# A change to a kernel

A Trainium2 kernel in raw Bass. Each change is traced through the code before it is run; then its result is given, and at the end why.

## The inputs

From the reference program:

~~~python
kernel_name = 'mk_flamingo_gated_d4_seqx_r4_42fd64'
~~~

The reference program's inputs, by name, type and shape:

~~~text
x: float32 [2, 1024, 256]
ctx_768: float32 [2, 77, 192]
mask_BxS2_bk0: bool [2, 77]
g_xattn: float32 [4]
g_ffn: float32 [4]
L0_xattn_ln1_g: float32 [256]
L0_xattn_ln1_b: float32 [256]
L0_xattn_ln2_g: float32 [192]
L0_xattn_ln2_b: float32 [192]
L0_xattn_Wq: float32 [256, 256]
L0_xattn_bq: float32 [256]
L0_xattn_Wk: float32 [192, 256]
L0_xattn_bk: float32 [256]
L0_xattn_Wv: float32 [192, 256]
L0_xattn_bv: float32 [256]
L0_xattn_Wo: float32 [256, 256]
L0_xattn_bo: float32 [256]
L0_ffn_gate_w: float32 [8, 256]
L0_ffn_gate_bias: float32 [8]
L0_ffn_Wu: float32 [8, 1024, 256]
L0_ffn_bu: float32 [8, 1024]
L0_ffn_Wd: float32 [8, 256, 1024]
L0_ffn_bd: float32 [8, 256]
L0_ffn_sWu: float32 [1024, 256]
L0_ffn_sbu: float32 [1024]
L0_ffn_sWd: float32 [256, 1024]
L0_ffn_sbd: float32 [256]
L1_xattn_ln_x_g: float32 [192]
L1_xattn_ln_x_b: float32 [192]
L1_xattn_ln_l_g: float32 [256]
L1_xattn_ln_l_b: float32 [256]
L1_xattn_qn_g: float32 [64]
L1_xattn_kn_g: float32 [64]
L1_xattn_Wq: float32 [256, 256]
L1_xattn_Wkv: float32 [512, 192]
L1_xattn_Wlkv: float32 [512, 256]
L1_xattn_Wo: float32 [256, 256]
L1_xattn_bo: float32 [256]
L1_ffn_gate_w: float32 [8, 256]
L1_ffn_gate_b: float32 [8]
L1_ffn_expert_w: float32 [8, 256, 256]
L1_ffn_expert_b: float32 [8, 256]
L2_xattn_Wq: float32 [256, 256]
L2_xattn_bq: float32 [256]
L2_xattn_Wk: float32 [192, 256]
L2_xattn_bk: float32 [256]
L2_xattn_Wv: float32 [192, 256]
L2_xattn_bv: float32 [256]
L2_xattn_Wo: float32 [256, 256]
L2_xattn_bo: float32 [256]
L2_xattn_ln_gamma: float32 [256]
L2_xattn_ln_beta: float32 [256]
L2_ffn_Wg: float32 [256, 1024]
L2_ffn_bg: float32 [1024]
L2_ffn_Wu: float32 [256, 1024]
L2_ffn_bu: float32 [1024]
L2_ffn_Wd: float32 [1024, 256]
L2_ffn_bd: float32 [256]
L2_ffn_Wq: float32 [256, 512]
L2_ffn_keys: float32 [4, 64, 2, 64]
L2_ffn_down_embed: float32 [1024, 256]
L2_ffn_up_embed: float32 [1024, 256]
L3_xattn_Wq: float32 [256, 512]
L3_xattn_Wk: float32 [192, 512]
L3_xattn_Wv: float32 [192, 512]
L3_xattn_Wo: float32 [512, 256]
L3_xattn_bo: float32 [256]
L3_ffn_W1: float32 [8, 256, 1024]
L3_ffn_b1: float32 [8, 1024]
L3_ffn_W2: float32 [8, 1024, 256]
L3_ffn_b2: float32 [8, 256]
L3_ffn_Wr: float32 [256, 8]
L3_ffn_br: float32 [8]
~~~

## The kernel

This version passes the check below. Parts that the changes do not touch are left out, as marked.

~~~python
import concourse.bass as bass
from concourse import mybir
from concourse.alu_op_type import AluOpType as ALU
from contextlib import ExitStack
F32 = mybir.dt.float32
F32R = mybir.dt.float32r
U32 = mybir.dt.uint32
U8 = mybir.dt.uint8
ACT = mybir.ActivationFunctionType
X_AXIS = mybir.AxisListType.X
P = 128
B, S, D = 2, 1024, 256
KC, DC = 77, 192
TILES = B * S // P
TPB = S // P
CT = 4
CHUNKS = TILES // CT
CPB = CHUNKS // B
CTOK = CT * P
KD = D // P
EXPERTS = 8
SBUF_BYTES = 212800
BANK = 512
FLT_MAX = 3.4028234663852886e38
LN_EPS = 1e-5
WB = 1024
HALF = 512
MLP_PARTS = 4
L0_HALVES = (EXPERTS + 1) * 2
L3_HALVES = EXPERTS * 2
BLOCKS = (["a0", "a1", "a1k"] + [f"f1_{i}" for i in range(4)] + ["a2"]
          + [f"m2u_{i}" for i in range(MLP_PARTS)] + ["m2d_0", "m2d_1", "pq", "pd_0", "pd_1", "a3q", "a3o"]
          + [f"f{k}{way}_{i}" for k, n in ((0, L0_HALVES), (3, L3_HALVES)) for i in range(n) for way in "ud"])
COLS = {}
# ... lines 35 to 40 left out
NCOLS = _n
ROWS = ["bo0", "bo1", "bd2", "bo3", "gamma2", "beta2", "bq2", "bo2"]
GATED_ROWS = {"bo0": 0, "bo1": 1, "bd2": 6, "bo3": 3, "gamma2": 2, "beta2": 2}
class Hold:
    def __init__(self, it, free):
        self.it, self.free, self.done, self.over = it, free, None, False
    def until(self, *counts):
        assert not self.over, "a buffer is used after it was handed on"
        self.done = list(counts)
class Ring:
    def __init__(self, buffers):
        self.held, self.turn = [Hold(b, []) for b in buffers], 0
        for h in self.held:
            h.done = []
    def take(self):
        i = self.turn % len(self.held)
        was = self.held[i]
        assert was.done is not None, f"{was.it} is handed on before its holder has said when it is done"
        was.over = True
        self.held[i] = Hold(was.it, was.done)
        self.turn += 1
        return self.held[i]
class Job:
    def __init__(self, kind, phases, tile=0, c=0, b=0, layer=0, key=0, item=0, h=0, name="", gain=None, second=False,
                 big=False, whole=False, final=False, plain=False):
        self.kind, self.phases, self.tile, self.c, self.b, self.layer, self.key = kind, phases, tile, c, b, layer, key
        self.item, self.h, self.name, self.gain, self.second = item, h, name, gain, second
        self.big, self.whole, self.final, self.plain = big, whole, final, plain
class Signals:
    def __init__(self, semaphore):
        self.semaphore, self.sems, self.counts = semaphore, {}, {}
    def raised(self, name, by=1):
        if name not in self.counts or self.counts[name] >= 2000:
            n = sum(k[0] == name for k in self.sems)
            self.sems[name, n] = self.semaphore(f"{name}_{n}")
            self.sems[name, -1] = self.sems[name, n]
            self.counts[name] = 0
        self.counts[name] += by
        return (self.sems[name, -1], self.counts[name])
class Steps:
    def __init__(self, signals, name):
        self.signals, self.name, self.at = signals, name, None
    def next(self):
        self.at = self.signals.raised(self.name)
        return (self.at[0], 1)
def along(ap, axis, n):
    u = ap.unsqueeze(axis)
    shape = list(u.shape)
    shape[axis] = n
    return u.to_broadcast(shape)
def tiles_of(c):
    return range(c * CT, (c + 1) * CT)
def chunks_of(b):
    return range(b * CPB, (b + 1) * CPB)
def timeline():
    slots = {}
    def put(slot, rank, job, phase):
        slots.setdefault(slot, []).append((rank, len(slots.get(slot, [])), job, phase))
    def small(job, at, offsets=None):
        for p in range(job.phases):
            put(at + (offsets[p] if offsets else p), 1, job, p)
        return at + (offsets[-1] if offsets else job.phases - 1) + 1
    def weights(name, at, hi_at, whole=False):
        job = Job("weight", 3, name=name, whole=whole)
        return small(job, at, [0, max(0, hi_at - at), max(0, hi_at - at)])
    def expert(layer, b, e, at, pace=1.0):
        n = EXPERTS + (1 if layer == 0 else 0)
        plain = (layer, b) in ((0, 1), (3, 0))
        def slot(step):
            return at + int(step * pace + 4) - 4
# ... lines 111 to 125 left out
    def experts(layer, b, at, first, last, pace=1.0):
        for e in range(first, last):
            expert(layer, b, e, at + int((e - first) * 16 * pace), pace)
        return at + int((last - first) * 16 * pace)
    def tokens(key, c, at, gain=None, second=False, offsets=None):
        return small(Job("tokens", 4 if second else 3, key=key, c=c, gain=gain, second=second), at, offsets)
    def attend(layer, b, at, pace, aside=False):
        n = {0: 7, 3: 7}[layer]
        ready, end = None, at
        for i, c in enumerate(chunks_of(b)):
            for k, t in enumerate(tiles_of(c)):
                done = small(Job("attention", n, layer=layer, tile=t, b=b), at + int((i * CT + k) * pace))
            s = tokens(2 * layer + 1, c, max(done, end - 2), offsets=[0, 2, 5] if aside else None)
            ready = s if ready is None else ready
            end = small(Job("router", 4, layer=layer, key=2 * layer + 1, c=c), s + (1 if aside else 0),
                        [0, 1, 4, 6] if aside else [0, 1, 3, 5])
        return ready, end
# ... lines 143 to 259 left out
def build_program(nc, A):
    ctx = ExitStack()
    with ctx:
        place = [(nc.sbuf_usable_end - SBUF_BYTES + 63) // 64 * 64]
        def sb(name, shape, dt=F32, over=None):
            size = 4
            for k in shape[1:]:
                size *= k
            off = place[0] if over is None else over
            if over is None:
                place[0] += (size + 31) // 32 * 32
                assert place[0] <= nc.sbuf_usable_end, f"no room for {name}"
            return nc.alloc_sbuf_tensor_at(name, shape, dt, offset=off)
        def sem(name):
            return ctx.enter_context(nc.semaphore(name))
        signals = Signals(sem)
        raised = signals.raised
        X = sb("X", [P, TILES, D])
        XTh = sb("XT_hi", [P, KD, B * S], F32R)
        XTl = sb("XT_lo", [P, KD, B * S], F32R)
        def split_buffer(name, n):
            at = place[0]
            hi, lo = sb(f"{name}_hi", [P, n], F32R), sb(f"{name}_lo", [P, n], F32R)
            return hi, lo, sb(f"{name}_raw", [P, n], F32, at + 4 * n), at
        def h_buffer(name):
            hi, lo, raw, at = split_buffer(name, CTOK)
            return hi, lo, raw, sb(f"{name}_whole", [P, 2 * CTOK], F32, at)
        def weight_slot(name):
            hi, lo, raw, at = split_buffer(name, WB)
            return hi, lo, raw, sb(f"{name}_whole", [P, 2 * WB], F32, at), f"{name}_load"
# ... lines 290 to 302 left out
        ONES = sb("ONES", [P, 1024], F32, keys1_at)
        MASK = sb("MASK", [P, 1024], F32, keys1_at + 4096)
        SIM = sb("SIM", [P, 8, 64], F32, keys1_at + 8192)
        GRID = sb("GRID", [P, 2, 256], F32, keys1_at + 10240)
        EXB = sb("EXB", [P, 64 + 256 + 32], F32, keys1_at + 12288)
        RY = sb("RY", [P, 4, 64], F32, keys1_at + 13696)
# ... lines 309 to 322 left out
        KEYS = sb("KEYS", [P, 4, P], F32, keys1_at + 16384)
# ... lines 324 to 339 left out
        RW = sb("RW", [P, CHUNKS, CT, EXPERTS + 1])
# ... lines 341 to 349 left out
        CA = sb("CA", [P, 4, 8])
        CX = sb("CX", [P, 4, 16])
        pz = sb("pz", [P, 16])
        wide = [ctx.enter_context(nc.psum_tensor(f"wide{i}", [P, 2 * BANK], F32)) for i in range(2)]
        banks = ([w[:, i * BANK:(i + 1) * BANK] for w in wide for i in range(2)]
                 + [ctx.enter_context(nc.psum_tensor(f"bank{i}", [P, BANK], F32)) for i in range(4, 8)])
        up_ring, small_banks, ops_ring = Ring(banks[0:2]), Ring(banks[4:7]), Ring(banks[7:8])
# ... lines 357 to 359 left out
        def col(name, i=0, n=P):
            return cols[0:n, COLS[name][0] + i:COLS[name][0] + i + 1]
        def row(name):
            return rows[:, ROWS.index(name), :]
        HEADS = {0: 1, 2: 16, 3: 8}
        EDIM = {0: 256, 2: 256, 3: 512}
        GATE = {0: 0, 1: 1, 3: 2}
# ... lines 367 to 374 left out
        W, at = {}, {"keys1_region": [], "keys23": [], "scratch": [], "router": [], "ones": [], "summing": None}
# ... lines 376 to 426 left out
        def plan_context1(j, p):
            if p == 0:
                j.w = p_ring.take()
                for _ in range(2):
                    j.loaded = raised("ctxw1_load", 16)
            else:
                plan_key_tail(j, p - 1)
                if p == 1:
                    j.w.until(j.kv_done)
# ... lines 436 to 452 left out
        def plan_keys1(j, p):
            plan_key_tail(j, p)
            if p == 0:
                c = j.tile // CT
                j.xt, j.w = xt_at[c], W["a1k"]
                xt_free[c] = [j.kv_done]
                j.w.hold.until(j.kv_done)
# ... lines 460 to 503 left out
        def plan_weight(j, p):
            if p == 0:
                j.hold = (big_ring if j.big else small_ring).take()
                j.loaded = raised(j.hold.it[4], 16)
                W[j.name] = j
            elif not j.whole and not j.plain:
                if p == 1:
                    j.hi = raised("weight_hi")
                else:
                    j.lo = raised("weight_lo")
# ... lines 514 to 548 left out
        def plan_out(j, n_e, w, p, first):
            if p == 0:
                j.ot, j.ot_hi, j.ot_lo = ot_ring.take(), raised("out_hi"), raised("out_lo")
                j.ops.until(j.ot_hi, j.ot_lo)
            else:
                j.po, j.projected = small_banks.take(), raised("out_projected")
                j.ot.until(j.projected)
                w.hold.until(j.projected)
                if j.layer != 2:
                    j.x_added = raised("x_added")
                    j.po.until(j.x_added)
                    x_at[j.tile] = j.x_added
        def plan_row(j):
            j.x_old, j.x_seen = x_at[j.tile], x_seen[j.tile]
            j.row_added = raised("row_added")
        def plan_attention(j, p):
            if j.layer == 0:
                plan_attention0(j, p)
            else:
                plan_attention3(j, p)
        def plan_query(j, c):
            j.xt = xt_at[c]
            j.ps, j.q_done = small_banks.take(), raised("q_done")
            xt_free[c] = [j.q_done]
            j.w.hold.until(j.q_done)
        def plan_attention0(j, p):
# ... lines 575 to 596 left out
            elif p == 5:
                j.ops, j.summed = ops_ring.take(), raised("values_done")
                j.pT.until(j.summed)
                at["keys23"] = [j.summed]
# ... lines 601 to 603 left out
        def plan_cosine(j, p):
# ... lines 605 to 608 left out
                if i == 0:
                    at["q2"] = h_ring.take()
                j.chunk_q = at["q2"]
                j.q = j.chunk_q.it[3][:, i * D:(i + 1) * D]
                j.sq, j.tn, j.q_at = qs_ring.take(), tn_ring.take(), raised("q_biased")
                j.ps.until(j.q_at)
                j.squared, j.pow = raised("q_squared"), raised("norm_pow")
                j.sq.until(j.squared)
            elif p == 1:
                j.ps2, j.turned, j.qT, j.qT_at = small_banks.take(), raised("q_turned"), qT_ring.take(), raised("qT_copied")
                j.ps2.until(j.qT_at)
                j.scale = raised("q_scale")
            elif p == 2:
                j.up = [up_ring.take() for _ in range(2)]
                j.wide_free = [j.up[0].free + j.up[1].free, acc_free[0] + acc_free[1]]
                j.pb, j.scored, j.exp = p_ring.take(), [raised("scored") for _ in range(2)], [raised("score_exp") for _ in range(2)]
                j.qT.until(j.scored[1])
                for u in j.up:
                    u.until(j.exp[0])
                for k in range(2):
                    acc_free[k] = [j.exp[1]]
                j.tn.until(j.exp[1])
                j.q_row = raised("row_added")
            elif p in (3, 4):
                if p == 3:
                    j.pT, j.ps4, j.p_turned, j.pT_at = big_ring.take(), [], [], []
                for k in range(2):
                    j.ps4.append(small_banks.take())
                    j.p_turned.append(raised("p_turned"))
                    j.pT_at.append(raised("pT_copied") if k == 0 else raised("pT_moved"))
                    j.ps4[-1].until(j.pT_at[-1])
                if p == 4:
                    j.pb.until(j.p_turned[3])
            elif p == 5:
                j.ops, j.pv, j.on, j.on_at = ops_ring.take(), raised("values_done"), qs_ring.take(), raised("out_normal")
                j.pT.until(j.pv)
                j.ops.until(j.on_at)
                at["keys23"] = [j.pv]
                j.ot, j.ot_hi = ot_ring.take(), raised("out_hi")
            elif p == 6:
                j.ot_lo = raised("out_lo")
                j.on.until(j.ot_lo)
            elif p == 7:
                j.po, j.projected, j.z_at = small_banks.take(), raised("out_projected"), raised("z_added")
                j.ot.until(j.projected)
                j.w.hold.until(j.projected)
                j.po.until(j.z_at)
            elif p == 8:
                j.ln, j.eps, j.pow2 = ln_ring.take(), raised("z_eps"), raised("rstd_pow")
            else:
                j.z_gamma = raised("z_gamma")
                j.z_beta = raised("z_beta")
                j.ln.until(j.z_gamma)
                j.x_old, j.x_seen = x_at[j.tile], x_seen[j.tile]
                j.x_added = raised("x_pool_added")
                x_at[j.tile] = j.x_added
                if i == CT - 1:
                    j.chunk_q.until(j.x_added)
        def plan_attention3(j, p):
            if p == 0:
                j.w, j.wo, j.kv = W["a3q"], W["a3o"], at["kv3"]
                plan_query(j, j.tile // CT)
                j.qs, j.q_at = qs_ring.take(), raised("q_copied")
                j.ps.until(j.q_at)
            elif p == 1:
                j.ps2, j.turned, j.qT, j.qT_at = small_banks.take(), raised("q_turned"), qT_ring.take(), raised("qT_copied")
                j.qs.until(j.turned)
                j.ps2.until(j.qT_at)
            elif p == 2:
                j.tn, j.pb = tn_ring.take(), p_ring.take()
                j.ps3, j.scored, j.shifted = [], [], []
                for g in range(2):
                    j.ps3.append(small_banks.take())
# ... lines 682 to 699 left out
            elif p == 5:
                j.ops, j.pv = ops_ring.take(), [raised("values_done") for _ in range(2)]
                for g in range(2):
                    j.pT[g].until(j.pv[g])
                at["keys23"] = [j.pv[1]]
                plan_out(j, 4, j.wo, 0, 2)
            else:
# ... lines 707 to 728 left out
        def plan_pair1(j, p):
# ... lines 730 to 771 left out
            else:
                if j.h == 0:
                    j.q.ops = ops_ring.take()
                j.pv = raised("values_done")
                for i in range(2):
                    j.pT[i].until(j.pv)
                j.q.pv = j.pv
                j.q.scaled = raised("out_scaled")
                j.rs.until(j.q.scaled)
                j.scaled = j.q.scaled
                at["keys23"] = [j.scaled]
        def plan_out1(j, p):
            if p == 0:
                j.layer, j.w = 1, W["a1"]
                j.q = at["q1", j.tile]
                j.ops = j.q.ops
                plan_row(j)
                at["keys1_region"] = [j.q.pv]
            plan_out(j, 2, j.w, p, 2)
        def plan_router(j, p):
# ... lines 792 to 917 left out
        def plan_keys(j, p):
            j.old = at["scratch"] + at["keys1_region"]
            j.loaded = raised("keys_load", 16)
            at["keys"] = j.loaded
# ... lines 922 to 987 left out
        def plan_store(j, p):
            j.x_added = x_at[j.c * CT + p]
            at["stored"] = raised("out_store", 16)
        PLAN = {"load": plan_load, "context": plan_context, "context0": plan_context0, "context1": plan_context1,
# ... lines 992 to 997 left out
        def product(e, out, lhs, rhs, first, last):
            (lh, ll), (rh, rl) = lhs, rhs
            e.matmul(out, lh, rh, start=first, stop=False, skip_group_check=True)
            e.matmul(out, lh, rl, start=False, stop=False, skip_group_check=True)
            return e.matmul(out, ll, rh, start=False, stop=last, skip_group_check=True)
        def xt(k, lo, hi):
            return (XTh[:, k, lo:hi], XTl[:, k, lo:hi])
        def wv(job, lo, hi):
            return (job.hold.it[0][:, lo:hi], job.hold.it[1][:, lo:hi])
        def tensor(e):
            def turn(out, in_):
                n = in_.shape[0]
                return e.transpose(out, in_, ident[0:n, 0:n])
            def wait_weights(job):
                e.wait_ge(*job.hi)
                e.wait_ge(*job.lo)
            def wait_xt(j):
                e.wait_ge(*j.xt[0])
                e.wait_ge(*j.xt[1])
            def wait_free(hold):
                for t in hold.free:
                    e.wait_ge(*t)
            def query(j, n):
                t0 = j.tile * P
                wait_xt(j)
                wait_weights(j.w)
                wait_free(j.ps)
                for k in range(KD):
                    m = product(e, j.ps.it[:, 0:n], xt(k, t0, t0 + P), wv(j.w, k * n, (k + 1) * n), k == 0, k == KD - 1)
                m.then_inc(j.q_done[0], 1)
            def turn_query(j, src, ready, n):
                e.wait_ge(*ready)
                wait_free(j.ps2)
                for i in range(n):
                    m = turn(j.ps2.it[:, i * P:(i + 1) * P], src.it[:, i * P:(i + 1) * P])
                m.then_inc(j.turned[0], 1)
            def project_out(j, w, w0, n):
                e.wait_ge(*j.ot_hi)
                e.wait_ge(*j.ot_lo)
                wait_weights(w)
                wait_free(j.po)
                hi, lo = j.ot.it
                for i in range(n):
                    m = product(e, j.po.it[:, 0:D], (hi[:, i * P:(i + 1) * P], lo[:, i * P:(i + 1) * P]),
                                wv(w, w0 + i * D, w0 + (i + 1) * D), i == 0, i == n - 1)
                m.then_inc(j.projected[0], 1)
            def turn_keys(j, parts):
                e.wait_ge(*j.normal)
                wait_free(j.ps2)
                for i in range(2):
                    m = turn(j.ps2.it[:, i * P:i * P + parts], j.kn_words[0:parts, i * P:(i + 1) * P])
                m.then_inc(j.turned[0], 1)
            for j, p in order:
# ... lines 1051 to 1069 left out
                elif kind == "context0":
# ... lines 1071 to 1080 left out
                    elif p == 2:
                        w3 = j.w.it[:, 0:1024].rearrange("p (k n) -> p k n", k=2)
                        for i in range(2):
                            wait_free(j.pv[i])
                            for k, n in ((0, P), (1, DC - P)):
                                m = e.matmul(j.pv[i].it[0:KC, 0:D], ctxT[1][0:n, k, i * KC:(i + 1) * KC],
                                             w3[0:n, k, D:2 * D], start=k == 0, stop=k == 1)
                            m.then_inc(j.v_done[i][0], 1)
# ... lines 1089 to 1151 left out
                elif kind == "attention":
# ... lines 1153 to 1157 left out
                    elif layer == 0:
# ... lines 1159 to 1172 left out
                        elif p == 5:
                            e.wait_ge(*j.pT_at)
                            wait_free(j.ops)
                            for i in range(2):
                                m = e.matmul(j.ops.it[:, i * P:(i + 1) * P], V0[:, j.tile // TPB, i * P:(i + 1) * P],
                                             j.pT.it[0:KC, 0:P], start=True, stop=True)
                            m.then_inc(j.summed[0], 1)
                        elif p == 6:
                            project_out(j, j.w, KD * 256, 2)
                    else:
                        if p == 2:
# ... lines 1184 to 1186 left out
                            for g in range(2):
                                wait_free(j.ps3[g])
                                for i in (2 * g, 2 * g + 1):
                                    m = e.matmul(j.ps3[g].it[:, 2 * (i % 2) * KC:2 * (i % 2 + 1) * KC],
                                                 j.qT.it[:, i * P:(i + 1) * P],
                                                 KT3[:, i, :, :].rearrange("p h k -> p (h k)"), start=True, stop=True)
                                m.then_inc(j.scored[g][0], 1)
                        elif p == 4:
# ... lines 1195 to 1201 left out
                        elif p == 5:
                            wait_free(j.ops)
                            for g in range(2):
                                e.wait_ge(*j.pT_at[g])
                                for h in range(4):
                                    hh = 4 * g + h
                                    m = e.matmul(j.ops.it[64 * (hh % 2):64 * (hh % 2) + 64, (hh // 2) * P:(hh // 2 + 1) * P],
                                                 V3[:, hh * 64:(hh + 1) * 64], j.pT[g].it[0:KC, h * P:(h + 1) * P],
                                                 start=True, stop=True)
                                m.then_inc(j.pv[g][0], 1)
                        elif p == 6:
                            project_out(j, j.wo, 0, 4)
                elif kind == "cosine":
                    if p == 0:
                        query(j, D)
                    elif p == 1:
                        e.wait_ge(*j.q_at)
                        wait_free(j.ps2)
                        for i in range(2):
                            m = turn(j.ps2.it[:, i * P:(i + 1) * P], j.q[:, i * P:(i + 1) * P])
                        m.then_inc(j.turned[0], 1)
                    elif p == 2:
                        e.wait_ge(*j.qT_at)
                        for t in j.kv:
                            e.wait_ge(*t)
                        for i in range(2):
                            for t in j.wide_free[i]:
                                e.wait_ge(*t)
                            for r in range(2):
                                m = e.matmul(wide[i][:, r * BANK:r * BANK + 4 * KC], j.qT.it[64 * r:64 * r + 64, i * P:(i + 1) * P],
                                             KT2[64 * r:64 * r + 64, i, :, :].rearrange("p h k -> p (h k)"), start=True, stop=True)
                            m.then_inc(j.scored[i][0], 1)
                    elif p in (3, 4):
                        if p == 3:
                            e.wait_ge(*j.exp[1])
                        for g in (2 * p - 6, 2 * p - 5):
                            wait_free(j.ps4[g])
                            for h in range(4):
                                m = turn(j.ps4[g].it[0:KC, h * P:(h + 1) * P], j.pb.it[:, (4 * g + h) * KC:(4 * g + h + 1) * KC])
                            m.then_inc(j.p_turned[g][0], 1)
                    elif p == 5:
                        for t in j.pT_at:
                            e.wait_ge(*t)
                        e.wait_ge(*at["load"].ones2)
                        wait_free(j.ops)
                        pT = j.pT.it[3]
                        for i in range(2):
                            for values in (True, False):
                                for two in range(2):
                                    for q4 in range(4):
                                        hh = 8 * i + 2 * q4 + two
                                        c0 = i * P if values else D + i * P
                                        m = e.matmul(j.ops.it[32 * q4:32 * q4 + 32, c0:c0 + P],
                                                     V2[:, hh // 2, two, :] if values else ones2[:, two, :],
                                                     pT[0:KC, hh * P:(hh + 1) * P], start=two == 0, stop=two == 1)
                        m.then_inc(j.pv[0], 1)
                    elif p == 7:
                        project_out(j, j.w, KD * 256, 2)
                elif kind == "query1":
                    if p == 0:
                        query(j, D)
                    elif p == 2:
                        turn_query(j, j.qn, j.normal, 2)
                    elif p == 3:
                        e.wait_ge(*j.qT_at)
                        e.wait_ge(*j.k1)
                        wait_free(j.ps3)
                        for h in (0, 2, 1, 3):
                            r = 64 * (h % 2)
                            if h == 1:
                                e.wait_ge(*j.halfway)
                            m = e.matmul(j.ps3.it[:, h * KC:(h + 1) * KC], j.qT.it[r:r + 64, (h // 2) * P:(h // 2 + 1) * P],
                                         KT1[r:r + 64, h // 2, S:S + KC], start=True, stop=True)
                            if h == 2:
                                m.then_inc(j.halfway[0], 1)
                        m.then_inc(j.scored[0], 1)
                elif kind == "pair1":
                    c = j.h
                    if p == 0:
                        e.wait_ge(*j.q.qT_at)
                        e.wait_ge(*j.k1)
                        for r in range(2):
                            for t in j.wide_free[r]:
                                e.wait_ge(*t)
                        for n in range(2):
                            for r in range(2):
                                m = e.matmul(wide[r][:, n * BANK:(n + 1) * BANK], j.q.qT.it[64 * r:64 * r + 64, c * P:(c + 1) * P],
                                             KT1[64 * r:64 * r + 64, c, n * 512:(n + 1) * 512], start=True, stop=True)
                                if n == 1:
                                    m.then_inc(j.scored[r][0], 1)
                    elif p == 2:
                        for r in range(2):
# ... lines 1294 to 1311 left out
                    elif p == 4:
                        if c == 0:
                            wait_free(j.q.ops)
                        for i in (0, 1, 2):
                            e.wait_ge(*j.pT_at[i])
                        for blk in (TPB,) + tuple(range(TPB)):
# ... lines 1318 to 1321 left out
                            for r in range(2):
                                src = j.pT[0].it[0:KC, r * P:(r + 1) * P] if blk == TPB else j.pT_words[r][:, blk * P:(blk + 1) * P]
                                m = e.matmul(j.q.ops.it[64 * r:64 * r + 64, c * P:(c + 1) * P],
                                             V1[0:kp, blk, (2 * c + r) * 64:(2 * c + r + 1) * 64], src, start=blk == TPB and c == 0,
                                             stop=blk == TPB - 1, skip_group_check=True)
                        m.then_inc(j.pv[0], 1)
                elif kind == "out1":
                    if p == 1:
                        project_out(j, j.w, 512, 2)
                elif kind == "router":
# ... lines 1332 to 1348 left out
                    elif p == 3:
                        e.wait_ge(*j.rwT_at)
                        for i in range(2):
                            wait_free(j.ps3[i])
                            for t in range(2):
                                q = 2 * i + t
                                m = e.matmul(j.ps3[i].it[:, t * D:(t + 1) * D], j.rwT.it[r0:r0 + ne, q * P:(q + 1) * P],
                                             bdown[r0:r0 + ne, :], start=True, stop=True)
                            m.then_inc(j.biased[i][0], 1)
                elif kind == "expert":
# ... lines 1359 to 1370 left out
                    elif p > 15:
# ... lines 1372 to 1382 left out
                        for i in range(CT):
# ... lines 1384 to 1387 left out
                            if j.plain:
                                m = e.matmul(out, raw[:, i * P:(i + 1) * P], j.wd[f // 4].hold.it[2][:, f % 4 * D:(f % 4 + 1) * D],
                                             start=f == 0 and i % 2 == 0, stop=f == 7, skip_group_check=True)
                            else:
                                m = product(e, out, (hh[:, i * P:(i + 1) * P], hl[:, i * P:(i + 1) * P]),
# ... lines 1393 to 1435 left out
                elif kind == "peer":
# ... lines 1437 to 1441 left out
                    elif p == 2:
# ... lines 1443 to 1445 left out
                        for i in range(4):
                            m = e.matmul(j.ps3.it[:, i * P:(i + 1) * P], j.qT.it[:, i * P:(i + 1) * P], KEYS[:, i, :],
                                         start=True, stop=True)
                        m.then_inc(j.scored[0], 1)
                    elif p == 14:
# ... lines 1451 to 1473 left out
        def scalar(e):
            steps = Steps(signals, "scalar_step")
            def wait_free(hold):
                for t in hold.free:
                    e.wait_ge(*t)
            def key_values(j, parts, slot):
                e.wait_ge(*j.kv_done)
                for t in j.region:
                    e.wait_ge(*t)
                e.activation(V1[0:parts, slot, :], j.ps.it[0:parts, D:2 * D], ACT.Copy).then_inc(j.v_at[0], 1)
                wait_free(j.kn)
                e.activation(j.kn_words[0:parts, 0:D], j.ps.it[0:parts, 0:D], ACT.Copy).then_inc(j.raw[0], 1)
                e.activation(j.kn_words[0:parts, D:2 * D], j.ps.it[0:parts, 0:D], ACT.Square).then_inc(j.squared[0], 1)
            def key_columns(j, parts, key0):
                e.wait_ge(*j.turned)
                e.activation(KT1[:, :, key0:key0 + parts],
                             j.ps2.it[:, 0:2 * P].rearrange("p (e k) -> p e k", e=2)[:, :, 0:parts], ACT.Copy,
                             scale=col("kng")).then_inc(j.kt_at[0], 1)
            def out_high(j, n):
                wait_free(j.ot)
                e.activation(j.ot.it[0][:, 0:n * P], j.ops.it[:, 0:n * P], ACT.Copy).then_inc(j.ot_hi[0], 1)
            for j, p in order:
                kind, b = j.kind, j.b
# ... lines 1497 to 1566 left out
                elif kind == "attention":
# ... lines 1568 to 1585 left out
                    else:
# ... lines 1587 to 1601 left out
                        elif p == 5:
                            e.wait_ge(*j.pv[1])
                            out_high(j, 4)
                elif kind == "cosine":
# ... lines 1606 to 1628 left out
                    elif p == 5:
                        e.wait_ge(*j.on_at)
                        wait_free(j.ot)
                        e.activation(j.ot.it[0][:, 0:2 * P], j.on.it[:, 0:2 * P], ACT.Copy).then_inc(j.ot_hi[0], 1)
                elif kind == "query1":
                    if p == 0:
# ... lines 1635 to 1727 left out
        def vector(e):
            steps = Steps(signals, "vector_step")
            def wait_free(hold):
                for t in hold.free:
                    e.wait_ge(*t)
            def statistics(src, ln, n, parts, eps):
                st6, mv, rs = ln
                for i in range(n):
                    e.bn_stats(st6[0:parts, i, :], src(i)).then_inc(*steps.next())
                e.wait_ge(*steps.at)
                for i in range(n):
                    e.bn_aggr(mv[0:parts, i, :], st6[0:parts, i, :]).then_inc(*steps.next())
                e.wait_ge(*steps.at)
                e.tensor_scalar(rs[0:parts, 0:n], mv[0:parts, 0:n, 1], LN_EPS, None, ALU.add).then_inc(eps[0], 1)
            def normalise(src, dst, ln, n, parts, normal):
                st6, mv, rs = ln
                for i in range(n):
                    m = e.tensor_scalar(dst(i), src(i), mv[0:parts, i, 0:1], rs[0:parts, i:i + 1], ALU.subtract, ALU.mult)
                m.then_inc(normal[0], 1)
            def head_norms(j, sq, parts, tn):
                e.wait_ge(*j.pow)
                e.wait_ge(*j.raw)
                q3 = sq[0:parts, 0:D].rearrange("p (h d) -> p h d", d=64)
                e.tensor_tensor(q3, q3,
                                along(tn[0:parts, 0:4], 2, 64), ALU.mult).then_inc(j.normal[0], 1)
            def head_sums(j, sq, parts, tn):
                e.wait_ge(*j.squared)
                wait_free(j.tn)
                e.tensor_reduce(tn[0:parts, 4:8], sq[0:parts, D:2 * D].rearrange("p (h d) -> p h d", d=64), X_AXIS,
                                ALU.add).then_inc(*steps.next())
                e.wait_ge(*steps.at)
                e.tensor_scalar(tn[0:parts, 0:4], tn[0:parts, 4:8], 1 / 64, 1e-16, ALU.mult, ALU.max).then_inc(j.summed[0], 1)
            def inverse_norm(j, tn, parts, factor):
                e.wait_ge(*j.pow)
                e.tensor_scalar(tn[0:parts, 0:1], tn[0:parts, 0:1], 1e-12, None, ALU.max).then_inc(*steps.next())
                e.wait_ge(*steps.at)
                return e.reciprocal(tn[0:parts, 1:2], tn[0:parts, 0:1])
            def out_low(j, n):
                e.wait_ge(*j.ot_hi)
                hi, lo = j.ot.it
                e.tensor_tensor(lo[:, 0:n * P], j.ops.it[:, 0:n * P], hi[:, 0:n * P].bitcast(F32),
                                ALU.subtract).then_inc(j.ot_lo[0], 1)
            def residual(j, layer):
                e.wait_ge(*j.projected)
                e.wait_ge(*j.row_added)
                e.scalar_tensor_tensor(X[:, j.tile, :], j.po.it[:, 0:D], tg[:, layer:layer + 1], X[:, j.tile, :],
                                       ALU.mult, ALU.add).then_inc(j.x_added[0], 1)
            def normal_p(j, pb, n, sums):
                tn = j.tn.it
                e.wait_ge(*j.exp[-1] if n == 16 else j.exp)
                p3 = pb[:, 0:n * KC].rearrange("p (h k) -> p h k", k=KC)
                e.tensor_reduce(tn[:, 0:n], p3, X_AXIS, ALU.add).then_inc(*steps.next())
                e.wait_ge(*steps.at)
                e.reciprocal(tn[:, 28:28 + n], tn[:, 0:n]).then_inc(*steps.next())
                e.wait_ge(*steps.at)
                e.tensor_tensor(p3, p3, along(tn[:, 28:28 + n], 2, KC), ALU.mult).then_inc(j.normal[0], 1)
            for j, p in order:
# ... lines 1785 to 1809 left out
                elif kind == "context0":
                    if p == 2:
                        e.wait_ge(*j.row)
                        for i in range(2):
                            e.wait_ge(*j.v_done[i])
                            e.tensor_tensor(V0[:, i, :], j.pv[i].it[0:KC, 0:D], j.r.it[0:KC, 0:D],
                                            ALU.add).then_inc(j.v_at[i][0], 1)
                elif kind in ("context1", "keys1"):
# ... lines 1818 to 1881 left out
                elif kind == "attention":
                    layer = j.layer
                    if layer == 0:
# ... lines 1885 to 1891 left out
                        elif p == 2:
                            e.wait_ge(*j.scored)
                            wait_free(j.tn)
                            e.tensor_reduce(j.tn.it[:, 20:21], j.ps3.it[:, 0:KC], X_AXIS, ALU.max,
                                            negate=True).then_inc(j.top[0], 1)
                        elif p == 3:
                            tn = j.tn.it
                            e.wait_ge(*j.exp)
                            e.reciprocal(tn[:, 28:29], tn[:, 0:1]).then_inc(*steps.next())
                            e.wait_ge(*steps.at)
                            e.tensor_scalar(j.pb.it[:, 0:KC], j.pb.it[:, 0:KC], tn[:, 28:29], None,
# ... lines 1903 to 1907 left out
                    else:
                        if p == 2:
# ... lines 1910 to 1912 left out
                            for g in range(2):
                                e.wait_ge(*j.scored[g])
                                pv = j.ps3[g].it[:, 0:4 * KC].rearrange("p (h k) -> p h k", k=KC)
                                top = tn[:, 20 + 4 * g:24 + 4 * g]
                                e.tensor_reduce(top, pv, X_AXIS, ALU.max).then_inc(*steps.next())
                                e.wait_ge(*steps.at)
                                e.tensor_tensor(j.pb.it[:, g * 4 * KC:(g + 1) * 4 * KC].rearrange("p (h k) -> p h k", k=KC), pv,
                                                along(top, 2, KC), ALU.subtract).then_inc(j.shifted[g][0], 1)
                        elif p == 3:
                            normal_p(j, j.pb.it, 8, None)
                        elif p == 4:
                            e.wait_ge(*j.p_turned[1])
                            wait_free(j.pT[1])
                            e.tensor_copy(j.pT[1].it[0:KC, :], j.ps4[1].it[0:KC, :]).then_inc(j.pT_at[1][0], 1)
                        elif p == 5:
                            out_low(j, 4)
                        elif p == 6:
                            residual(j, 3)
                elif kind == "cosine":
                    tn = j.tn.it
                    if p == 0:
                        e.wait_ge(*j.q_done)
                        wait_free(j.chunk_q)
                        e.tensor_tensor(j.q, j.ps.it[:, 0:D], row("bq2"), ALU.add).then_inc(j.q_at[0], 1)
                    elif p == 1:
                        e.wait_ge(*j.pow)
                        e.tensor_scalar(tn[:, 16:17], tn[:, 16:17], 1e-12, None, ALU.max).then_inc(*steps.next())
                        e.wait_ge(*steps.at)
                        e.reciprocal(tn[:, 18:19], tn[:, 16:17]).then_inc(*steps.next())
                        e.wait_ge(*steps.at)
                        e.tensor_scalar(tn[:, 17:18], tn[:, 18:19], 0.25, None, ALU.mult).then_inc(j.scale[0], 1)
                    elif p in (3, 4):
                        g = 2 * p - 5
                        e.wait_ge(*j.p_turned[g])
                        if p == 3:
                            wait_free(j.pT)
                        e.tensor_copy(j.pT.it[3][0:KC, g * 512:(g + 1) * 512], j.ps4[g].it[0:KC, :]).then_inc(j.pT_at[g][0], 1)
                    elif p == 5:
                        e.wait_ge(*j.pv)
                        wait_free(j.on)
                        e.reciprocal(j.on.it[:, D:2 * D], j.ops.it[:, D:2 * D]).then_inc(*steps.next())
                        e.wait_ge(*steps.at)
                        e.tensor_tensor(j.on.it[:, 0:D], j.ops.it[:, 0:D], j.on.it[:, D:2 * D], ALU.mult).then_inc(j.on_at[0], 1)
                    elif p == 6:
                        e.wait_ge(*j.ot_hi)
                        hi, lo = j.ot.it
                        e.tensor_tensor(lo[:, 0:D], j.on.it[:, 0:D], hi[:, 0:D].bitcast(F32), ALU.subtract).then_inc(j.ot_lo[0], 1)
                    elif p == 7:
                        e.wait_ge(*j.projected)
                        e.wait_ge(*j.q_row)
                        e.tensor_tensor(j.q, j.po.it[:, 0:D], j.q, ALU.add).then_inc(j.z_at[0], 1)
                    elif p == 8:
                        e.wait_ge(*j.z_at)
                        wait_free(j.ln)
                        statistics(lambda i: j.q, j.ln.it, 1, P, j.eps)
                    elif p == 9:
                        e.wait_ge(*j.pow2)
                        n = steps.next()
                        normalise(lambda i: j.q, lambda i: j.q, j.ln.it, 1, P, n)
                        e.wait_ge(*steps.at)
                        e.tensor_tensor(j.q, j.q, row("gamma2"), ALU.mult).then_inc(j.z_gamma[0], 1)
                elif kind == "query1":
                    if p == 0:
                        head_sums(j, j.qn.it, P, j.tn.it)
                    elif p == 1:
                        head_norms(j, j.qn.it, P, j.tn.it)
                    elif p == 2:
                        e.wait_ge(*j.turned)
                        wait_free(j.qT)
                        e.tensor_scalar(j.qT.it[:, 0:2 * P], j.ps2.it[:, 0:2 * P], col("qng"), 0.125, ALU.mult,
                                        ALU.mult).then_inc(j.qT_at[0], 1)
                    else:
                        bb = j.tile // TPB
                        s3 = j.sc.it[:, :].rearrange("p (h k) -> p h k", k=KC)
                        e.wait_ge(*j.scored)
                        wait_free(j.sc)
                        e.tensor_tensor(s3, j.ps3.it[:, 0:4 * KC].rearrange("p (h k) -> p h k", k=KC),
                                        along(maskf[:, bb, :], 1, 4), ALU.mult).then_inc(j.masked[0], 1)
                        e.wait_ge(*j.masked)
                        e.tensor_tensor(s3, s3, along(maskn[:, bb, :], 1, 4), ALU.add).then_inc(j.sc_at[0], 1)
                elif kind == "pair1":
                    tn = j.tn.it
                    if p == 0:
                        wait_free(j.tn)
                        e.wait_ge(*j.q.sc_at)
                        for r in range(2):
# ... lines 1999 to 2002 left out
                            e.wait_ge(*steps.at)
                            e.tensor_reduce(tn[:, o + 3:o + 4], tn[:, o:o + 2], X_AXIS, ALU.max, negate=True).then_inc(j.top[r][0], 1)
                    elif p == 1:
                        t2 = tn[:, 0:16].rearrange("p (r k) -> p r k", k=8)
# ... lines 2007 to 2009 left out
                        e.wait_ge(*steps.at)
                        e.reciprocal(t2[:, :, 7], t2[:, :, 6]).then_inc(*steps.next())
                        wait_free(j.rs)
                        for t in j.region:
# ... lines 2014 to 2023 left out
                    else:
                        out = j.q.ops.it[:, j.h * P:(j.h + 1) * P]
                        e.wait_ge(*j.pv)
                        e.wait_ge(*j.rsT_at)
                        e.tensor_tensor(out, out, j.rs.it[:, P:2 * P], ALU.mult).then_inc(j.scaled[0], 1)
# ... lines 2029 to 2033 left out
                elif kind == "router":
                    lf = [sm[:, i, :] for i in range(8)]
                    L = [f.rearrange("p (t e) -> p t e", e=8) for f in lf]
                    gate, ne = tg[:, 4 + j.layer:5 + j.layer], EXPERTS
                    def top_two(src):
                        for i in range(CT):
                            m = e.max(L[2][:, i, :], src[:, i, :])
                        m.then_inc(*steps.next())
                        e.wait_ge(*steps.at)
                    def over_sum():
                        e.wait_ge(*steps.at)
                        e.reciprocal(lf[4][:, 8:8 + CT], lf[4][:, 0:CT]).then_inc(*steps.next())
                        e.wait_ge(*steps.at)
                        e.tensor_tensor(L[1], L[1], along(lf[4][:, 8:8 + CT], 2, ne), ALU.mult).then_inc(*steps.next())
                        e.wait_ge(*steps.at)
# ... lines 2049 to 2146 left out
                elif kind == "peer":
# ... lines 2148 to 2214 left out
                    elif p == 9:
# ... lines 2216 to 2219 left out
                        e.wait_ge(*steps.at)
                        e.reciprocal(pz[:, 4:8], pz[:, 0:4]).then_inc(*steps.next())
                        t8 = T8[:, :, :].rearrange("p h a -> p (h a)")
                        e.tensor_reduce(t8, GRID[:, 0, :].rearrange("p (h b) -> p h b", b=8), X_AXIS, ALU.add)
# ... lines 2224 to 2266 left out
            def wait_free(hold):
                for t in hold.free:
                    e.wait_ge(*t)
            def root(rs, power, done):
                e.tensor_tensor(rs, rs, power, ALU.pow).then_inc(done[0], 1)
            def add_row(j, layer):
                e.wait_ge(*j.x_old)
                e.wait_ge(*j.x_seen)
                e.tensor_tensor(X[:, j.tile, :], X[:, j.tile, :], row(f"bo{layer}"), ALU.add).then_inc(j.row_added[0], 1)
# ... lines 2276 to 2350 left out
            def wait_free(hold):
                for t in hold.free:
                    e.wait_ge(*t)
            def load_halves(w, name, token):
                w3 = w.it[:, 0:1024].rearrange("p (k n) -> p k n", k=2)
                wait_free(w)
                e.dma_start(w3[:, 0, :], A[name][0:P, :]).then_inc(token[0], 16)
                e.dma_start(w3[0:DC - P, 1, :], A[name][P:DC, :]).then_inc(token[0], 16)
# ... lines 2359 to 2413 left out
def lay_out(np, inputs):
    def kmajor(w):
        k, n = w.shape
        return np.ascontiguousarray(w.reshape(k // P, P, n).transpose(1, 0, 2).reshape(P, -1))
    def block(*parts):
        out = np.zeros((P, WB), np.float32)
        at = 0
        for p in parts:
            out[:, at:at + p.shape[1]] = p
            at += p.shape[1]
        return out
# ... lines 2425 to 2453 left out
    def put(name, v):
        v = np.asarray(v, np.float32).reshape(-1)
        at, n = COLS[name]
        full = np.zeros(n * P, np.float32)
        full[:v.size] = v
        cols[:, at:at + n] = full.reshape(n, P).T
# ... lines 2460 to 2479 left out
    return {
# ... lines 2481 to 2484 left out
        "iota": np.tile(np.arange(64, dtype=np.float32), (P, 1)),
        "rank8": np.tile(np.arange(8, dtype=np.float32) - 100, (P, 1)),
# ... lines 2487 to 2496 left out
def kernel(**inputs):
# ... lines 2498 to 2503 left out
    for name, a in laid.items():
        a = np.ascontiguousarray(a)
        arrays["in_" + name] = a
        A[name] = nc.dram_tensor("in_" + name, a.shape, mybir.dt.from_np(a.dtype), kind="ExternalInput").ap()
    A["out"] = nc.dram_tensor("out_0", (B, S, D), F32, kind="ExternalOutput").ap()
# ... lines 2509 to 2512 left out
~~~

## The check

Each version is built for the chip and then run in the instruction-level simulator with its race detector on. The run must end, and the outputs must be finite and agree with the reference within bounds. A version can fail by a data race, a semaphore race, a deadlock, NaN or inf, wrong values, a read of memory that it has not written, or a refusal by the build. The simulator fills memory that was never written with NaN and refuses most reads of bytes that still belong to an earlier tile. The race detector takes semaphore waits and drains, with what follows from them, as order. Queue order serves between TensorE's matmuls and transposes, except in the row-tile case below; on another engine it does not order a compute instruction's write after an earlier compute instruction's read, whatever the distance. It also counts as data races, when nothing orders them, two engines on one PSUM bank and 32-partition quadrant, reads included; two matmuls from different row tiles of one tiling mode into one bank and quadrant; and two Pool instructions in which different Q7 cores both read or both write the same 16 partitions, the cores being counted from each operand's start partition. A wait on an engine's compute instruction covers its earlier compute instructions. Most reads of SBUF or PSUM bytes last written under another tensor's name are refused, padding included.

## Change 1, to the kernel above

~~~diff
--- before.py
+++ after.py
@@ -642,6 +642,8 @@
             elif p == 5:
                 j.ops, j.pv, j.on, j.on_at = ops_ring.take(), raised("values_done"), qs_ring.take(), raised("out_normal")
                 j.pT.until(j.pv)
+                j.ps5, j.sums_done, j.inverted = small_banks.take(), raised("sums_done"), raised("sums_inverted")
+                j.ps5.until(j.inverted)
                 j.ops.until(j.on_at)
                 at["keys23"] = [j.pv]
                 j.ot, j.ot_hi = ot_ring.take(), raised("out_hi")
@@ -1243,18 +1245,19 @@
                         for t in j.pT_at:
                             e.wait_ge(*t)
                         e.wait_ge(*at["load"].ones2)
+                        wait_free(j.ps5)
                         wait_free(j.ops)
                         pT = j.pT.it[3]
-                        for i in range(2):
-                            for values in (True, False):
+                        for values in (False, True):
+                            for i in range(2):
                                 for two in range(2):
                                     for q4 in range(4):
                                         hh = 8 * i + 2 * q4 + two
-                                        c0 = i * P if values else D + i * P
-                                        m = e.matmul(j.ops.it[32 * q4:32 * q4 + 32, c0:c0 + P],
+                                        out = j.ops if values else j.ps5
+                                        m = e.matmul(out.it[32 * q4:32 * q4 + 32, i * P:(i + 1) * P],
                                                      V2[:, hh // 2, two, :] if values else ones2[:, two, :],
                                                      pT[0:KC, hh * P:(hh + 1) * P], start=two == 0, stop=two == 1)
-                        m.then_inc(j.pv[0], 1)
+                            m.then_inc((j.pv if values else j.sums_done)[0], 1)
                     elif p == 7:
                         project_out(j, j.w, KD * 256, 2)
                 elif kind == "query1":
@@ -1948,10 +1951,11 @@
                             wait_free(j.pT)
                         e.tensor_copy(j.pT.it[3][0:KC, g * 512:(g + 1) * 512], j.ps4[g].it[0:KC, :]).then_inc(j.pT_at[g][0], 1)
                     elif p == 5:
+                        e.wait_ge(*j.sums_done)
+                        wait_free(j.on)
+                        e.reciprocal(j.on.it[:, D:2 * D], j.ps5.it[:, 0:D]).then_inc(j.inverted[0], 1)
                         e.wait_ge(*j.pv)
-                        wait_free(j.on)
-                        e.reciprocal(j.on.it[:, D:2 * D], j.ops.it[:, D:2 * D]).then_inc(*steps.next())
-                        e.wait_ge(*steps.at)
+                        e.wait_ge(*j.inverted)
                         e.tensor_tensor(j.on.it[:, 0:D], j.ops.it[:, 0:D], j.on.it[:, D:2 * D], ALU.mult).then_inc(j.on_at[0], 1)
                     elif p == 6:
                         e.wait_ge(*j.ot_hi)
~~~

### Trace

1. The hunks, in order.
   - plan_cosine p 5: takes a third-party bank `j.ps5` from `small_banks` (banks 4 to 6), raises `sums_done` and `sums_inverted`, and releases ps5 at `inverted`.
   - tensor, cosine p 5: adds `wait_free(j.ps5)`, makes `values` the outer loop (False first), sends the sums to ps5 columns 0:256 instead of ops columns 256:512, and adds an increment per `values` pass.
   - vector, cosine p 5: waits for `sums_done` and on's freedom, takes the reciprocal from ps5 and increments `inverted`. It then waits for `pv` and `inverted` before the multiply. One `vector_step` increment and its wait disappear.

2. Ring bookkeeping. `take()` asserts `was.done is not None`. The new hold gets `j.ps5.until(j.inverted)` in the same call, so it never trips that assertion itself. It shifts every later small bank by one place. Could some other holder still have `done` None when the ring comes round? Printed takers set it within the call that takes: `j.ps.until(j.q_at)`, `j.ps2.until(j.qT_at)`, `j.ps4[-1].until(...)` and `j.po.until(j.z_at)`. plan_router, plan_peer, plan_query1, plan_expert and others are left out in part; their holds are not visible and are not guessed at.

3. Ring by hand with this job alone, starting at bank 4. Phase 0 ps takes 4, phase 1 ps2 takes 5, phase 3 ps4[0], ps4[1] take 6 and 4, phase 4 ps4[2], ps4[3] take 5 and 6. Phase 5 ps5 takes 4, whose old holder is ps4[1], freed by `pT_moved` of g 1. Phase 7 po takes 5. In the real order other jobs come between, but each take copies the last holder's tokens into `free`.

4. Can TensorE write ps5 while an old reader is in the bank? `wait_free(j.ps5)` stands before all 32 matmuls and waits for the last holder's tokens. In the lone case this is vector's `tensor_copy` into `pT.it[3][0:KC, 512:1024]`. The next holder waits for `inverted`, which is on the reciprocal, the sole reader of ps5. Both sides of the bank's tenure have a semaphore.

5. Could `wait_free(j.ps5)` form a cycle? TensorE at phase 5 needs a token of an earlier taker. Printed consumers increment in the phase that took the bank: vector p 0 `q_at`, p 3 and 4 `pT_at[g]` for g 1 and 3, p 7 `z_at`. Those stand earlier in `order`, and need only work that is earlier still. Vector at phase 5 waits for `sums_done`, whose matmuls need pT_at, ones2, ps5 and ops freedom, and no vector instruction of this phase. The ops bank waits for the former holder's tokens, from an earlier entry. No cycle appears in the printed lines; the scalar copies for cosine p 1 to 4 are left out.

6. Loop and has_written bits. First trip: values False, i 0, two 0, q4 0 gives hh 0, output ps5[0:32, 0:128], start True. q4 1, 2, 3 give hh 2, 4, 6 on partitions 32, 64, 96. Then two 1 gives hh 1, 3, 5, 7 with start False on the same columns. The Trainium skill's PSUM page puts the zero region at the bank times the written quadrants. In quadrant 0 the sequence is start (columns 0:128), add, start (columns 128:256, i 1, hh 8), add (hh 9). The second start clears bits of a group already complete, and no data. Last sum: i 1, two 1, q4 3, hh 15, ps5[96:128, 128:256]. The values pass repeats this in bank 7. No two groups are open at once in a quadrant.

7. Does the reordering change numbers? Sum column i*P + token of partition 32*q4 + d previously stood at D + i*P + token. Now ps5 0:256 is read into on D:2D, and the multiply pairs ops[:, 0:D] with it. Index for index this is the same division; `ones2[:, two, :]` and `V2[:, hh // 2, two, :]` are chosen with the same hh and two. Values match.

8. Coverage of the read. The reciprocal reads ps5[:, 0:256] on 128 partitions. The sum pass writes 4 quadrants x 2 column blocks of 128, each with a start. Everything read is written, under the same bank tensor. The old columns 256:512 of ops have no remaining reader: scalar p 5 reads `j.on.it`, vector p 6 reads `j.on.it`.

9. Row tiles. Every matmul takes `pT[0:KC, ...]`, 77 contraction rows from partition 0, so they all belong to one row tile; the output start selects the column tile. Earlier users of the bank with 64-row tiles were drained by their reader's token. There is no row-tile conflict.

10. Increments. The `then_inc` is now inside `for values`, after both i loops. In the False pass m is the hh 15 sum matmul and raises `sums_done`; in the True pass m is the hh 15 value matmul and raises `pv`. Each fires once per job, matching one `raised` each. With 16 layer-2 tiles, `sums_done` reaches 16, under the 2000 rollover. The Trainium skill states in its TensorE page that matmuls complete in program order, so `pv` covers the sums too and `j.pT.until(j.pv)` still protects pT from its next writer.

11. Overlap. Vector's reciprocal may run while TensorE writes values. It reads one of banks 4 to 6; TensorE writes bank 7. Is vector in bank 7 then? Its first bank-7 access is the multiply, after `e.wait_ge(*j.pv)`. TensorE's next move into bank 7 waits for `on_at`. There is no collision.

12. SBUF side. `wait_free(j.on)` now precedes the reciprocal, the first write to on, and still follows only a TensorE wait. The multiply reads on D:2D after `e.wait_ge(*j.inverted)`, so the read-after-write on VectorE has its semaphore. The removed pair `steps.next()` and `steps.at` had exactly that role. Later `steps.at` users shown here call `next` first; `over_sum` relies on its caller's step in router, unaffected by this removal. Scalar reads on 0:256 after `on_at`.

13. Legality and resources. The reciprocal has one PSUM input and fp32 SBUF output; the multiply has one PSUM and one SBUF input. ps5 uses 1 KiB of a 2 KiB bank, with no new allocation. One semaphore name is added, `sums_done`; the total cannot be formed with plans left out.

14. Weighing. No fault was met. The riskiest new access is the sum matmul into a rotating small bank, closed by `wait_free(j.ps5)` in front and `j.ps5.until(j.inverted)` behind. Remaining doubt lies in the hidden takers of the ring, whose hold could be caught by the shift, and in the semaphore total. The forecast is a pass.

Verdict before the run: it passes the check (chance of passing: 90 in 100).

### Result

The version passed the check.

## Why change 1 passed

A near version failed with a data race:

~~~text
PsumBankConflict: PSUM bank conflict (core 0): DVE READ(bank7) and the earlier PE WRITE(bank7) both use PSUM bank 7, partitions 0-31, and nothing orders them: the earlier instruction is PE instruction #4377 and engine DVE is only synchronized with PE instructions through #4364.
Prior Instruction I-6741 :  PE Matmult out=[dt.float32@bank7_set+128:[[512, 32], [1, 128]]] in=[dt.float32@W2_whole_63_set+1152:[[2048, 77], [1, 128]], dt.float32@V2_127_set+288:[[512, 77], [1, 32]]] start_tensor_calc=False stop_tensor_calc=True tile_size=(128, 32) tile_position=(0, 0) 
[cut]
~~~

From that version to this one:

~~~diff
--- before.py
+++ after.py
@@ -643,5 +643,6 @@
                 j.ops, j.pv, j.on, j.on_at = ops_ring.take(), raised("values_done"), qs_ring.take(), raised("out_normal")
                 j.pT.until(j.pv)
-                j.sums_done = raised("sums_done")
+                j.ps5, j.sums_done, j.inverted = small_banks.take(), raised("sums_done"), raised("sums_inverted")
+                j.ps5.until(j.inverted)
                 j.ops.until(j.on_at)
                 at["keys23"] = [j.pv]
@@ -1245,4 +1246,5 @@
                             e.wait_ge(*t)
                         e.wait_ge(*at["load"].ones2)
+                        wait_free(j.ps5)
                         wait_free(j.ops)
                         pT = j.pT.it[3]
@@ -1252,6 +1254,6 @@
                                     for q4 in range(4):
                                         hh = 8 * i + 2 * q4 + two
-                                        c0 = i * P if values else D + i * P
-                                        m = e.matmul(j.ops.it[32 * q4:32 * q4 + 32, c0:c0 + P],
+                                        out = j.ops if values else j.ps5
+                                        m = e.matmul(out.it[32 * q4:32 * q4 + 32, i * P:(i + 1) * P],
                                                      V2[:, hh // 2, two, :] if values else ones2[:, two, :],
                                                      pT[0:KC, hh * P:(hh + 1) * P], start=two == 0, stop=two == 1)
@@ -1952,7 +1954,7 @@
                         e.wait_ge(*j.sums_done)
                         wait_free(j.on)
-                        e.reciprocal(j.on.it[:, D:2 * D], j.ops.it[:, D:2 * D]).then_inc(*steps.next())
+                        e.reciprocal(j.on.it[:, D:2 * D], j.ps5.it[:, 0:D]).then_inc(j.inverted[0], 1)
                         e.wait_ge(*j.pv)
-                        e.wait_ge(*steps.at)
+                        e.wait_ge(*j.inverted)
                         e.tensor_tensor(j.on.it[:, 0:D], j.ops.it[:, 0:D], j.on.it[:, D:2 * D], ALU.mult).then_inc(j.on_at[0], 1)
                     elif p == 6:
~~~

The riskiest place is the early reciprocal. Vector now starts it after `e.wait_ge(*j.sums_done)`, while TensorE may still be issuing the value matmuls. That is safe only because the sums lie in another PSUM bank: `out = j.ops if values else j.ps5` sends them to a small bank, and the values go to bank 7. Vector first touches bank 7 in the multiply, behind `e.wait_ge(*j.pv)`. The new bank is guarded on both sides by `wait_free(j.ps5)` and `j.ps5.until(j.inverted)`, and the multiply's read of the reciprocal by `e.wait_ge(*j.inverted)`.

The near version kept both halves in `j.ops` (`c0 = i * P if values else D + i * P`) and read `j.ops.it[:, D:2 * D]` after `sums_done` alone. Its message shows a DVE read of bank 7 against PE instruction #4377, with DVE synchronized only through #4364. The prior matmul's second input is `V2_127_set`, so it is a value matmul; its output at +128 with 128 columns is the i = 1 half. The columns are disjoint from the sums, but bank and quadrant are the same. The deciding rule is in the message and in the Trainium skill's PSUM page: two engines on one bank and 32-partition quadrant must be ordered, whatever the columns.

The trace in hindsight. The forecast was right. Step 11 decided it: the reciprocal reads one of banks 4 to 6 while TensorE writes bank 7, and `pv` stands before the multiply. Steps 4 and 12 close the reuse of the new bank and the read of the reciprocal.

Step 2 left the other takers of the ring open, since several plan functions are left out in part, step 5 the scalar copies, and step 13 the semaphore total. The pass settles these for this build: no assertion, deadlock or refusal arose. It settles nothing about the chip.

To carry over. When a reader is moved to start before a matmul series has ended, check that the remaining matmuls write another PSUM bank or quadrant than the one it reads, or that they are ordered behind the reader; disjoint columns are not enough.
